# A change to a kernel

A Trainium2 kernel in raw Bass. Each change is traced through the code before it is run; then its result is given, and at the end why.

## The inputs

From the reference program:

~~~python
kernel_name = 'mk_cond_resid_d2_seqx_r2_4a87ed'
_drawn_inputs = setup_inputs
def setup_inputs(seed: int=0):
    np.random.seed(seed)
    _w = jnp.asarray
    def _rec_inputs():
        import jax
        import jax.numpy as jnp
        _rk = jax.random.key(seed)
        x = -0.000125 + 0.9999 * jax.random.normal(jax.random.fold_in(_rk, 1), (4, 1024, 512), jnp.float32)
        _lenS = 1024 - jax.random.randint(jax.random.fold_in(_rk, 7), (4,), 0, max(1, 1024 // 4) + 1, jnp.int32)
        _lenS2 = 1024 - jax.random.randint(jax.random.fold_in(_rk, 8), (4,), 0, max(1, 1024 // 4) + 1, jnp.int32)
        cond_1024 = 0.00513981 + 1.0024 * jax.random.normal(jax.random.fold_in(_rk, 11), (4, 512), jnp.float32)
        return (x, cond_1024)
    x, cond_1024 = _rec_inputs()
    def _L0_cond_setup():
        import jax, jax.numpy as jnp
        import numpy as np
        IN_FEATURES = 512
        OUT_FEATURES = 512
        BATCH = 32
        SEQ = 512
        EPS = 1e-08
        key = jax.random.key(seed)
        k1, k2, k3 = jax.random.split(key, 3)
        Efou = jax.random.normal(k1, (BATCH, SEQ, IN_FEATURES), dtype=jnp.float32)
        y = jax.random.normal(k2, (BATCH, IN_FEATURES), dtype=jnp.float32)
        weight = jax.random.normal(k3, (IN_FEATURES, OUT_FEATURES), dtype=jnp.float32)
        return {'Efou': Efou, 'y': y, 'weight': weight}
    _L0_cond_all = _L0_cond_setup()
    _L0_cond_in = {k: v for k, v in _L0_cond_all.items() if k in ('weight',)}
    del _L0_cond_all
    def _L1_cond_setup():
        import jax, jax.numpy as jnp
        import numpy as np
        D, HS, HE, E, K = (512, 1024, 512, 8, 2)
        B, T = (4, 512)
        N_SHARED = 1
        key = jax.random.key(seed)
        ks = jax.random.split(key, 9)
        g = lambda k, shape, s: jax.random.normal(k, shape, jnp.float32) * s
        return {'x': g(ks[0], (B, T, D), 1.0), 't_emb': g(ks[1], (B, D), 1.0), 'router_W': g(ks[2], (2 * D, E), 0.01), 'router_bias': jnp.zeros((E,), jnp.float32), 'w1': g(ks[3], (D, HS), 0.02), 'w3': g(ks[4], (D, HS), 0.02), 'w2': g(ks[5], (HS, D), 0.02), 'W1e': g(ks[6], (E, D, HE), 0.02), 'W2e': g(ks[7], (E, HE, D), 0.02)}
    _L1_cond_all = _L1_cond_setup()
    _L1_cond_in = {k: v for k, v in _L1_cond_all.items() if k in ('router_W', 'router_bias', 'w1', 'w3', 'w2', 'W1e', 'W2e')}
    del _L1_cond_all
    return {'x': x, 'cond_1024': cond_1024, 'L0_cond_weight': _L0_cond_in['weight'], 'L1_cond_router_W': _L1_cond_in['router_W'], 'L1_cond_router_bias': _L1_cond_in['router_bias'], 'L1_cond_w1': _L1_cond_in['w1'], 'L1_cond_w3': _L1_cond_in['w3'], 'L1_cond_w2': _L1_cond_in['w2'], 'L1_cond_W1e': _L1_cond_in['W1e'], 'L1_cond_W2e': _L1_cond_in['W2e']}
def setup_inputs(seed=0):
    import zlib
    import numpy as np
    out = dict(_drawn_inputs(seed))
    spreads = {'L1_cond_router_bias': (0.0, 0.769)}
    factors = {'L1_cond_router_W': 19.985}
    for name, (base, spread) in spreads.items():
        noise = np.random.default_rng([zlib.crc32(name.encode()), seed]).standard_normal(out[name].shape)
        drawn = base * np.exp(spread * noise) if base else spread * noise
        out[name] = jnp.asarray(drawn.astype(out[name].dtype))
    for name, factor in factors.items():
        out[name] = (out[name] * factor).astype(out[name].dtype)
    return out
~~~

## The kernel

This version passes the check below. Parts that the changes do not touch are left out, as marked.

~~~python
import numpy as np
import concourse.bass as bass
from concourse import mybir
from concourse.alu_op_type import AluOpType as ALU
from contextlib import ExitStack
FP32 = mybir.dt.float32
FP32R = mybir.dt.float32r
INT32 = mybir.dt.int32
ACT = mybir.ActivationFunctionType
AX = mybir.AxisListType
P = 128
BATCH, SEQ, D = 4, 1024, 512
TOK = BATCH * SEQ
DC = D // P
HS = 1024
HC = HS // P
HE = 512
E = 8
K = 2
BLK = 512
NBLK = TOK // BLK
SUB = BLK // P
NT = TOK // P
RING = 4
TILES = K * TOK // P + E - 1
PAIR = 2
PADDED = -(-TILES // PAIR) * PAIR
SLOTS = PADDED * P
TURNS = TILES // RING
PADROWS = P
Q = 32
PADS = (SLOTS - K * TOK) // P
ROW = D + 2
XB = 4
EPS = 1e-8
THIRD = 1.0 / 3.0
PIECE = 1024
HALF = DC * D
EP = E * 2 * HALF // PIECE
WRING = 4
HRING = 2 * WRING
KIB = 1024
C_ID, C_TRI, C_ONE, C_THR, C_REV, C_TIX, C_END = 0, 128, 256, 384, 416, 424, 424 + TILES
def piece_at(n, hc):
    if isinstance(n, int) and n < 2:
        half, m = HC // 2 * n, hc
    elif hc % 2 == 0:
        half, m = HC // 4 * (n + 2), hc // 2
    else:
        return None
    return half * 2 + m, half + m // 2, half + (m + 1) // 2, m % 2
def shared_moe_kernel(nc, xT, w0, condT, router_w, router_b, shared_w, expert_w, consts, tokid, padslots, padrows, out):
    ctx = ExitStack()
    with ctx:
        base = -(-nc.sbuf_base // 128) * 128
        def sb(name, shape, dt, kib):
            return nc.alloc_sbuf_tensor_at(name, [P] + shape, dt, offset=base + int(kib * KIB))
        def sem(name):
            return ctx.enter_context(nc.semaphore(name))
        x1t = sb("x1t", [2, DC, BLK], FP32, 0)
        w13h = sb("w13h", [HC, 2, DC, P], FP32R, 16)
        w13l = sb("w13l", [HC, 2, DC, P], FP32R, 48)
        wmh = sb("wmh", [2, DC, D], FP32R, 80)
        wml = sb("wml", [2, DC, D], FP32R, 96)
        w2h = wmh[:, :, :, :].rearrange("p b c n -> p (b c) n")
        w2l = wml[:, :, :, :].rearrange("p b c n -> p (b c) n")
        xin = sb("xin", [2, DC, BLK], FP32, 144)
# ... lines 68 to 70 left out
        xh = sb("xh", [2, DC, BLK], FP32R, 128)
        xl = sb("xl", [2, DC, BLK], FP32R, 112)
# ... lines 73 to 83 left out
        w0sq = sb("w0sq", [DC, D], FP32, 160)
# ... lines 85 to 90 left out
        w0s = sb("w0s", [DC, D], FP32, 184)
# ... lines 92 to 96 left out
        def small(name, shape, dt=FP32):
            n = 1
            for s in shape:
                n *= s
            t = sb(name, shape, dt, at[0])
            at[0] += -(-n * 4 // 32) * 32 / KIB
            assert base + at[0] * KIB <= nc.sbuf_usable_end
            return t
# ... lines 105 to 110 left out
        mod = small("mod", [DC, BATCH])
        modsq = small("modsq", [DC, BATCH])
        dvar = small("dvar", [DC, BATCH])
        dtmp = small("dtmp", [DC, BATCH])
        dsc = small("dsc", [DC, BATCH])
        rconst = small("rconst", [BATCH, E])
        score = small("score", [NT, E])
# ... lines 118 to 128 left out
        s32 = small("s32", [8, NT])
        pairs = [ctx.enter_context(nc.psum_tensor(f"banks{2 * i}", [P, 2, 512], FP32)) for i in range(4)]
        bank = [pairs[i // 2][:, i % 2, :] for i in range(8)]
        lin_ps, log_ps, misc_ps = bank[0:2], pairs[2], bank[6]
        a_ps, b_ps, o_ps = bank[0:2], bank[2:4], bank[4:8]
        rank_ps = bank[0]
        ht_ps, h_ps, y_ps = bank[0:2], bank[2:4], bank[6:8]
        x1t_d = nc.dram_tensor("x1t_d", [NBLK, P, DC, BLK], FP32)
        x1_d = nc.dram_tensor("x1_d", [TOK, D], FP32)
        xs_d = nc.dram_tensor("xs_d", [SLOTS, ROW], FP32)
        we_d = nc.dram_tensor("we_d", [EP, P, 2, PIECE], FP32R)
        xs_rec = xs_d[0:SLOTS, D:ROW].rearrange("(t p) c -> p t c", p=P).bitcast(INT32)
        small_in = sem("small_in")
        cond_in = sem("cond_in")
        w0_in = [sem(f"w0_in{k}") for k in range(2)]
        pads_in = sem("pads_in")
        xin_in = [sem(f"xin_in{j}") for j in range(2)]
        wraw_in = [sem(f"wraw_in{j}") for j in range(2)]
        xh_ready, xl_ready = sem("xh_ready"), sem("xl_ready")
        wmh_ready, wml_ready = sem("wmh_ready"), sem("wml_ready")
        prep = sem("prep")
        misc_done = sem("misc_done")
        root = sem("root")
        lin_done = sem("lin_done")
        x1t_done = sem("x1t_done")
# ... lines 154 to 157 left out
        w_high, w_split = sem("w_high"), sem("w_split")
        logit_done, score_done = sem("logit_done"), sem("score_done")
# ... lines 160 to 184 left out
        def _(sp):
            for j in range(2):
                sp.sem_inc(x1t_out[j], 16)
                sp.sem_inc(ehl_out[j], 16)
            sp.dma_start(cnd[:, :, :], condT).then_inc(cond_in, 16)
            for k in range(2):
                sp.dma_start(w0s[:, :, k * D // 2:(k + 1) * D // 2], w0[:, :, k * D // 2:(k + 1) * D // 2]).then_inc(w0_in[k], 16)
            sp.dma_start(rw[:, :, :], router_w).then_inc(small_in, 16)
            sp.dma_start(xin[:, 0], xT[0]).then_inc(xin_in[0], 16)
            sp.dma_start(cst[:, :], consts).then_inc(small_in, 16)
            sp.dma_start(rb[:, :], router_b).then_inc(small_in, 16)
            sp.dma_start(tid[:, :], tokid).then_inc(small_in, 16)
            sp.dma_start(xin[:, 1], xT[1]).then_inc(xin_in[1], 16)
            for j in range(2):
                sp.dma_start(wraw[:, j, :], shared_w[j]).then_inc(wraw_in[j], 16)
            sp.dma_start(out[TOK:TOK + PADROWS, :], padrows).then_inc(pads_in, 16)
            for n in range(NBLK):
                j = n % 2
                sp.wait_ge(xh_ready, 4 * n + 4)
                sp.wait_ge(x1t_done, 4 * n + 4 + 2)
                if n < NBLK - 2:
                    sp.dma_start(xin[:, j], xT[n + 2]).then_inc(xin_in[j], 16)
                else:
                    sp.wait_ge(x1t_out[j], 16 + 16)
                    sp.dma_start(xin[:, j], x1t_d[j]).then_inc(xin_in[j], 16)
                sp.dma_start(x1t_d[n], x1t[:, j]).then_inc(x1t_out[j], 16)
                sp.wait_ge(w_split, n + 1)
                sp.dma_start(wraw[:, j, :], shared_w[n + 2]).then_inc(wraw_in[j], 16)
# ... lines 213 to 219 left out
            def load_res(n):
                sp.wait_ge(o_done, 4 * n)
                sp.wait_ge(x1_out, 16 * (P // Q) * (n + 1))
                sp.dma_start(xres[:, :, :], x1_d[bass.ds(n * BLK, BLK), :].rearrange("(s p) d -> p s d", p=P)).then_inc(xres_in, 16)
            def store_out(n):
                sp.wait_ge(o_done, 4 * n + 4)
                sp.dma_start(out[bass.ds(n * BLK, BLK), :].rearrange("(s p) d -> p s d", p=P), outst[:, :, :]).then_inc(out_stored, 16)
            def store_x1(n):
                sp.wait_ge(x1_turned, DC * (n + 1))
                for g in range(P // Q):
                    sp.dma_start(x1_d[n * BLK:(n + 1) * BLK, g * P:(g + 1) * P].rearrange("(a t) d -> t a d", t=Q),
                                 x1tok[g * Q:(g + 1) * Q].rearrange("p a c n -> p a (c n)")).then_inc(x1_out, 16)
            def load_x1t(n, j):
                sp.wait_ge(xh_ready, 4 * (NBLK + n + 1))
                sp.wait_ge(xl_ready, 4 * (NBLK + n + 1))
                sp.wait_ge(x1_turned, DC * (n + 1))
                sp.dma_start(xin[:, j], x1t_d[bass.ds(n + 2, 1)].rearrange("a p c t -> p (a c) t")).then_inc(xin_in[j], 16)
            def move_piece(n, hc):
                q, _, half, j = piece_at(n, hc)
                if q + 1 < EP:
                    sp.wait_ge(ehl_out[1 - j], 16 * half + 16)
                    sp.dma_start(eraw[:, 1 - j, 1], expert_w[q + 1]).then_inc(er_in[1 - j], 16)
                sp.wait_ge(el_ready, q + 1)
                sp.dma_start(we_d[q].rearrange("p s n -> p (s n)").bitcast(FP32), ehl[:, j].bitcast(FP32)).then_inc(ehl_out[j], 16)
            for n in range(NBLK - 2):
                for hc in range(HC):
                    if piece_at(n, hc):
                        move_piece(n, hc)
                    if n == 0 and hc == 0:
                        store_x1(0)
                    if hc == 1:
                        if n:
                            store_out(n - 1)
                        load_res(n)
                    if hc == 5:
                        store_x1(n + 1)
                        load_x1t(n, n % 2)
            def table(row_, r, most):
                return sp.value_load(loads[0:1, row_, r:r + 1], min_val=0, max_val=most)
            def load_weight(i, e, place):
                sp.dma_start(we[:, place, i % 2].rearrange("p a h s c n -> p (a h) (s c n)").bitcast(FP32),
                             we_d[bass.ds(e * 4 + i % 2 * 2, 2)].rearrange("h p s n -> p h (s n)").bitcast(FP32)).then_inc(we_in[i % HRING], 16)
            def load_in_parts(i, e, place):
                for q in range(4):
                    sp.dma_start(we[:, bass.ds(place, 1), i % 2, q // 2, q % 2].rearrange("p a c n -> p (a c n)").bitcast(FP32),
                                 we_d[bass.ds(e * 4 + i % 2 * 2 + q // 2, 1), :, q % 2].rearrange("a p n -> p (a n)").bitcast(FP32)).then_inc(we_in[i % HRING], 16)
                    sp.wait_ge(we_in[i % HRING], 16 + 16 * (q + 1))
                sp.sem_inc(weights_in, 1)
            def weight_loaded(i):
                sp.wait_ge(we_in[i % HRING], 16 * (i // HRING) + 16)
                sp.sem_inc(weights_in, 1)
# ... lines 271 to 308 left out
        def _(pe):
            pe.sem_inc(lin_done, 1)
            pe.sem_inc(mm2_done, 1)
            for o in range(DC):
                if o % 2 == 0:
                    pe.wait_ge(prep, 3 + o // 2)
                for c in range(DC):
                    last = pe.matmul(misc_ps[:, o * BATCH:(o + 1) * BATCH], w0sq[:, c, o * P:(o + 1) * P], modsq[:, c, :],
                                     start=(c == 0), stop=(c == DC - 1))
            last.then_inc(misc_done, 1)
            def condition_logits():
                pe.wait_ge(prep, 5)
                pe.wait_ge(small_in, 64)
                for c in range(DC):
                    last = pe.matmul(misc_ps[:, 16:16 + BATCH * E], ones, condp[:, c].rearrange("p b e -> p (b e)"),
                                     start=(c == 0), stop=(c == DC - 1))
                last.then_inc(misc_done, 1)
            def linear(n, wb, j):
                for o in range(DC):
                    pe.wait_ge(x1t_done, 4 * n + o + 1)
                    for c in range(DC):
                        if o == 0:
                            pe.wait_ge(xl_ready, 4 * n + c + 1)
                        w_hi, w_lo = wmh[:, wb, c, o * P:(o + 1) * P], wml[:, wb, c, o * P:(o + 1) * P]
                        pe.matmul(lin_ps[o % 2][:, :], w_hi, xh[:, j, c, :], start=(c == 0), stop=False)
                        pe.matmul(lin_ps[o % 2][:, :], w_hi, xl[:, j, c, :], start=False, stop=False)
                        last = pe.matmul(lin_ps[o % 2][:, :], w_lo, xh[:, j, c, :], start=False, stop=(c == DC - 1))
                    last.then_inc(lin_done, 1)
            def logits(n, j):
                for o in range(DC):
                    pe.wait_ge(x1t_done, 4 * n + o + 1 + 2)
                    for s in range(SUB):
                        last = pe.matmul(log_ps[s * Q:(s + 1) * Q, n // 4, n % 4 * P:(n % 4 + 1) * P], rwide[:, o * E:o * E + Q],
                                         x1t[:, j, o, s * P:(s + 1) * P], start=(o == 0), stop=(o == DC - 1))
                last.then_inc(log_done, 1)
            for n in range(NBLK):
                if n % 2 == 0:
                    pe.wait_ge(wml_ready, DC * (n // 2 + 1))
                linear(n, n // 2 % 2, n % 2)
                if n:
                    logits(n - 1, (n - 1) % 2)
                else:
                    condition_logits()
            logits(NBLK - 1, 1)
            def up(n, hc, j):
                q = HC * n + hc
                if hc == 0:
                    pe.wait_ge(xl_ready, 4 * (NBLK + n + 1))
                pe.wait_ge(gm_done, q + 1)
                for ps, m in ((a_ps, 0), (b_ps, 1)):
                    for c in range(DC):
                        w_hi, w_lo = w13h[:, hc, m, c, :], w13l[:, hc, m, c, :]
                        pe.matmul(ps[hc % 2][:, :], w_hi, xh[:, j, c, :], start=(c == 0), stop=False)
                        pe.matmul(ps[hc % 2][:, :], w_hi, xl[:, j, c, :], start=False, stop=False)
                        last = pe.matmul(ps[hc % 2][:, :], w_lo, xh[:, j, c, :], start=False, stop=(c == DC - 1))
                last.then_inc(ab_done, 1)
            def down(n, hc):
                q = HC * n + hc
                pe.wait_ge(gl_ready, q + 1)
                if hc == 0:
                    pe.wait_ge(o_done, 4 * n)
                k = hc % 2
                for s in range(SUB):
                    g_hi, g_lo = gh[:, k, s * P:(s + 1) * P], gl[:, k, s * P:(s + 1) * P]
                    pe.matmul(o_ps[s][:, :], g_hi, w2h[:, hc, :], start=(hc == 0), stop=False)
                    pe.matmul(o_ps[s][:, :], g_hi, w2l[:, hc, :], start=False, stop=False)
                    last = pe.matmul(o_ps[s][:, :], g_lo, w2h[:, hc, :], start=False, stop=(hc == HC - 1))
                last.then_inc(down_done, 1)
            def shared_block(n, j):
                for hc in range(HC):
                    up(n, hc, j)
                    if hc:
                        down(n, hc - 1)
                    else:
                        down(n - 1, HC - 1)
            pe.wait_ge(w_split, HC)
            pe.wait_ge(x1t_done, DC * NBLK + 2)
            up(0, 0, 0)
            pe.wait_ge(logit_done, 1)
            for hc in range(1, HC):
                up(0, hc, 0)
                pe.wait_ge(w_split, HC + 1 + (hc - 1) // 2)
                down(0, hc - 1)
            for hc in range(HC):
                if hc == 5:
# ... lines 394 to 407 left out
            def transpose_h(t, k):
                pe.wait_ge(hid_done, t + 1 + 2)
                pe.wait_ge(hidt_done, t + 1)
                for c in range(DC):
                    last = pe.transpose(ht_ps[k % 2][:, c * P:(c + 1) * P], hid[:, k % 2, c * P:(c + 1) * P], ident)
                last.then_inc(th_done, 1)
            def product(ps, high, low, place, m):
                for c in range(DC):
                    w_hi, w_lo = (we[:, bass.ds(place, 1), m, c // 2, part, c % 2, :].rearrange("p a n -> p (a n)") for part in range(2))
                    pe.matmul(ps, high[:, c, :], w_hi, start=(c == 0), stop=False)
                    pe.matmul(ps, high[:, c, :], w_lo, start=False, stop=False)
                    last = pe.matmul(ps, low[:, c, :], w_hi, start=False, stop=(c == DC - 1))
                return last
            def expert_of(t):
                return (pe.value_load(turn_of[0:1, bass.ds(t, 1)], min_val=0, max_val=E - 1),
                        pe.value_load(place_of[0:1, bass.ds(t, 1)], min_val=0, max_val=WRING - 1))
            def matmul1(t, k):
                turn, place = expert_of(t)
                pe.wait_ge(weights_in, 2 * turn + 1)
                pe.wait_ge(xgt_done, t + 1 + 2)
                pe.wait_ge(hid_done, t + 1)
                product(h_ps[k % 2][:, :], xgth[:, k % 2], xgtl[:, k % 2], place, 0).then_inc(mm1_done, 1)
            def matmul2(t, k):
                turn, place = expert_of(t)
                pe.wait_ge(weights_in, 2 * turn + 2)
                pe.wait_ge(hidt_done, t + 1 + 2)
                pe.wait_ge(ys_done, t + 1)
                product(y_ps[k % 2][:, :], hidth[:, k % 2], hidtl[:, k % 2], place, 1).then_inc(mm2_done, 1)
# ... lines 436 to 453 left out
        @block.scalar
        def _(act):
            act.sem_inc(hid_done, 2)
            def x_high(j, c):
                act.activation(xh[:, j, c, :], xin[:, j, c, :], ACT.Copy).then_inc(xh_ready, 1)
            def weight_high(b):
                if b > 1:
                    act.wait_ge(lin_done, 2 * DC * (b - 1) + 1)
                for c in range(DC):
                    act.activation(wmh[:, b % 2, c, :], w0s[:, c, :], ACT.Copy,
                                   scale=mod[:, c, b:b + 1]).then_inc(wmh_ready, 1)
            for k in range(2):
                act.wait_ge(w0_in[k], 16)
            act.wait_ge(prep, 1)
            weight_high(0)
            act.wait_ge(xin_in[0], 16)
            for c in range(DC):
                x_high(0, c)
            act.wait_ge(prep, 6)
            act.activation(dtmp[:, :, :], dvar[:, :, :], ACT.Sqrt).then_inc(root, 1)
            for n in range(NBLK):
                act.wait_ge(xin_in[(n + 1) % 2], 16 * ((n + 1) // 2) + 16)
                act.wait_ge(lin_done, DC * n + 1)
                for c in range(DC):
                    x_high((n + 1) % 2, c)
                if n % 2 == 0 and n + 2 < NBLK:
                    weight_high(n // 2 + 1)
                act.wait_ge(wraw_in[n % 2], 16 * (n // 2) + 16)
                act.activation(w13h[:, n].rearrange("p m c n -> p (m c n)"), wraw[:, n % 2, :], ACT.Copy).then_inc(w_high, 1)
            def w2_high(g):
                act.wait_ge(wraw_in[g % 2], 16 * ((HC + g) // 2) + 16)
                act.wait_ge(lin_done, DC * NBLK + 1)
                act.activation(w2h[:, 2 * g:2 * g + 2, :].rearrange("p b n -> p (b n)"), wraw[:, g % 2, :],
                               ACT.Copy).then_inc(w_high, 1)
            w2_high(0)
            act.wait_ge(logit_done, 1)
            act.activation(score[:, :, :], score[:, :, :], ACT.Sigmoid).then_inc(score_done, 1)
            def gate(n, hc):
                act.wait_ge(ab_done, HC * n + hc + 1)
                act.activation(sil[:, hc % 2, :], a_ps[hc % 2][:, :], ACT.Silu).then_inc(sil_done, 1)
            def hidden_high(n, hc):
                act.wait_ge(gm_done, HC * n + hc + 1 + 2)
                act.activation(gh[:, hc % 2, :], gm[:, hc % 2, :], ACT.Copy).then_inc(gh_ready, 1)
            def next_high(n, hc, j, turn):
                if hc == 2:
                    act.wait_ge(xin_in[(j + 1) % 2], 16 * turn + 16)
                    act.wait_ge(ab_done, HC * n)
                if 2 <= hc < 2 + DC:
                    x_high((j + 1) % 2, hc - 2)
            def piece_high(n, hc):
                if piece_at(n, hc):
                    _, half, _, j = piece_at(n, hc)
                    act.wait_ge(er_in[j], 16 * half + 16)
                    act.activation(ehl[:, j, 0], eraw[:, j, 1], ACT.Copy).then_inc(eh_ready, 1)
            def block_steps(n, j, turn, pieces=True):
                for hc in range(HC):
                    gate(n, hc)
                    if turn is not None:
                        next_high(n, hc, j, turn)
                    hidden_high(n, hc)
                    if pieces:
                        piece_high(n, hc)
            for hc in range(HC):
                gate(0, hc)
                next_high(0, hc, 0, NBLK // 2)
                hidden_high(0, hc)
                if hc in (0, 2, 4):
                    w2_high(1 + hc // 2)
# ... lines 522 to 527 left out
            def load_rows(t, k, turn):
                j = k // PAIR % 2
                for g in range(P // Q):
                    act.dma_start(xg[g * Q:(g + 1) * Q, k % RING:k % RING + PAIR].rearrange("p t a n -> p (t a) n"),
                                  xs_d[bass.ds(t * P, PAIR * P), g * P:(g + 1) * P].rearrange("(a r) d -> r a d", r=Q)).then_inc(xg_in[j], 16)
            block_steps(NBLK - 1, 1, None, False)
            def take_x(t, k):
                act.wait_ge(xturn_done, t + 1)
                act.activation(xgth[:, k % 2], xgt[:, k % 2], ACT.Copy).then_inc(xgth_done, 1)
# ... lines 537 to 553 left out
        def _(dve):
            steps = [0]
            def then(ins):
                steps[0] += 1
                ins.then_inc(step, 1)
                dve.wait_ge(step, steps[0])
# ... lines 560 to 564 left out
            dve.wait_ge(cond_in, 16)
            dve.tensor_scalar(mod[:, :, :], cnd[:, :, :], float(np.float32(1.0) / np.sqrt(np.float32(D))), None, ALU.mult).then_inc(prep, 1)
            dve.wait_ge(prep, 1)
            dve.tensor_tensor(modsq[:, :, :], mod[:, :, :], mod[:, :, :], ALU.mult).then_inc(prep, 1)
            for k in range(2):
                half = slice(k * D // 2, (k + 1) * D // 2)
                dve.wait_ge(w0_in[k], 16)
                dve.tensor_tensor(w0sq[:, :, half], w0s[:, :, half], w0s[:, :, half], ALU.mult).then_inc(prep, 1)
            def x_low(m, j, c):
                dve.wait_ge(xh_ready, DC * m + c + 1)
                dve.tensor_tensor(xl[:, j, c, :], xin[:, j, c, :], xh[:, j, c, :].bitcast(FP32), ALU.subtract).then_inc(xl_ready, 1)
            def weight_low(b, c):
                dve.wait_ge(wmh_ready, DC * b + c + 1)
                dve.scalar_tensor_tensor(wml[:, b % 2, c, :], w0s[:, c, :], mod[:, c, b:b + 1],
                                         wmh[:, b % 2, c, :].bitcast(FP32), ALU.mult, ALU.subtract).then_inc(wml_ready, 1)
            for c in range(DC):
                weight_low(0, c)
            for c in range(DC):
                x_low(0, 0, c)
            dve.wait_ge(small_in, 64)
            dve.tensor_tensor(condp[:, :, :, :], cnd[:, :, :].unsqueeze(3).to_broadcast([P, DC, BATCH, E]),
                              rw[:, DC:2 * DC, :].unsqueeze(2).to_broadcast([P, DC, BATCH, E]), ALU.mult).then_inc(prep, 1)
            dve.wait_ge(misc_done, 1)
            dve.tensor_scalar(dvar[:, :, :].rearrange("p c b -> p (c b)"), misc_ps[:, 0:DC * BATCH], EPS, None,
                              ALU.add).then_inc(prep, 1)
            dve.wait_ge(root, 1)
            then(dve.reciprocal(dsc[:, :, :], dtmp[:, :, :]))
            then(dve.tensor_tensor(dtmp[:, :, :], dsc[:, :, :], dsc[:, :, :], ALU.mult))
            then(dve.tensor_tensor(dtmp[:, :, :], dtmp[:, :, :], dvar[:, :, :], ALU.mult))
            then(dve.tensor_scalar(dtmp[:, :, :], dtmp[:, :, :], -0.5, 1.5, ALU.mult, ALU.add))
            then(dve.tensor_tensor(dsc[:, :, :], dsc[:, :, :], dtmp[:, :, :], ALU.mult))
            for n in range(NBLK):
                j = n % 2
                for o in range(DC):
                    dve.wait_ge(lin_done, DC * n + o + 1 + 1)
                    if o == 0:
                        dve.wait_ge(x1t_out[j], 16 * (n // 2) + 16)
                        if n > 1:
                            dve.wait_ge(log_done, n - 1)
                    dve.scalar_tensor_tensor(x1t[:, j, o, :], lin_ps[o % 2][:, :], dsc[:, o, n // 2:n // 2 + 1],
                                             xin[:, j, o, :], ALU.mult, ALU.add).then_inc(x1t_done, 1)
                    if j == 0 and n + 2 < NBLK:
                        weight_low(n // 2 + 1, o)
                    for c in (range(o, o + 1) if n == 0 else ((), (), (0,), (1, 2, 3))[o]):
                        x_low(n + 1, (n + 1) % 2, c)
                dve.wait_ge(w_high, n + 1)
                w_hi = w13h[:, n].rearrange("p m c n -> p (m c n)").bitcast(FP32)
                dve.tensor_tensor(w13l[:, n].rearrange("p m c n -> p (m c n)"), wraw[:, j, :], w_hi, ALU.subtract).then_inc(w_split, 1)
            def w2_low(g):
                dve.wait_ge(w_high, HC + g + 1)
                dve.tensor_tensor(w2l[:, 2 * g:2 * g + 2, :].rearrange("p b n -> p (b n)"), wraw[:, g % 2, :],
                                  w2h[:, 2 * g:2 * g + 2, :].rearrange("p b n -> p (b n)").bitcast(FP32),
                                  ALU.subtract).then_inc(w_split, 1)
            w2_low(0)
            dve.wait_ge(misc_done, 2)
            then(dve.tensor_copy(rconst[:, :, :].rearrange("p b e -> p (b e)"), misc_ps[:, 16:16 + BATCH * E]))
            dve.wait_ge(log_done, NBLK)
            for half in range(2):
                then(dve.transpose(logq[:, half * NT // 2:(half + 1) * NT // 2, :].rearrange("p t e -> p (t e)"), log_ps[:, half, :]))
            dve.tensor_tensor(score[:, :, :].rearrange("p (b t) e -> p b t e", b=BATCH),
                              logq[:, :, 0:E].rearrange("p (b t) e -> p b t e", b=BATCH),
                              rconst[:, :, :].unsqueeze(2).to_broadcast([P, BATCH, NT // BATCH, E]), ALU.add).then_inc(logit_done, 1)
            def product(n, hc):
                dve.wait_ge(sil_done, HC * n + hc + 1)
                dve.scalar_tensor_tensor(gm[:, hc % 2, :], sil[:, hc % 2, :], THIRD, b_ps[hc % 2][:, :], ALU.mult, ALU.mult).then_inc(gm_done, 1)
            def hidden_low(n, hc):
                dve.wait_ge(gh_ready, HC * n + hc + 1)
                dve.tensor_tensor(gl[:, hc % 2, :], gm[:, hc % 2, :], gh[:, hc % 2, :].bitcast(FP32), ALU.subtract).then_inc(gl_ready, 1)
# ... lines 633 to 640 left out
            def turn_x1(n, j, c):
                if c == 0:
                    if isinstance(n, int) and n < 2:
                        if n:
                            dve.wait_ge(x1_out, 16 * (P // Q) * n)
                    else:
                        dve.wait_ge(out_stored, 16 * (n - 1))
                dve.transpose(x1tok[:, :, c, :], xin[:, j, c, :].rearrange("p (a t) -> p a t", t=Q)).then_inc(x1_turned, 1)
            def block_step(n, hc, j, more):
                product(n, hc)
                if more and 2 <= hc < 2 + DC:
                    x_low(NBLK + n + 1, (j + 1) % 2, hc - 2)
                hidden_low(n, hc)
                if more and hc in (4, 5):
                    turn_x1(n + 1, (j + 1) % 2, 2 * hc - 8)
                    turn_x1(n + 1, (j + 1) % 2, 2 * hc - 7)
            def row(r, shape=(NT, E), dt=None):
                v = rt[:, r, :] if dt is None else rt[:, r, :].bitcast(dt)
                return v.rearrange("p (a b) -> p a b", b=shape[1])
            def per_tile(v):
                return v.unsqueeze(2).to_broadcast([P, NT, E])
            def per_expert(v):
                return v.unsqueeze(1).to_broadcast([P, NT, E])
            SEL, KEY, CHOICE, MASK = 0, 1, (2, 3), 4
# ... lines 665 to 694 left out
            WITHIN, TOTAL, PING, PONG, POS = 0, 1, 5, 6, 7
            def scan_tiles():
                src = TOTAL
                for d, dst in ((1, PING), (2, PONG), (4, PING), (8, PONG), (16, PING)):
                    dve.tensor_copy(row(dst)[:, 0:d, :], row(src)[:, 0:d, :])
                    then(dve.tensor_tensor(row(dst)[:, d:NT, :], row(src)[:, d:NT, :], row(src)[:, 0:NT - d, :], ALU.add))
                    src = dst
# ... lines 702 to 738 left out
            def slot_rows():
                for k in range(K):
                    then(dve.tensor_tensor(row(PONG), row(CHOICE[k]), row(POS), ALU.mult))
                    then(dve.tensor_reduce(s32[:, 0, :], row(PONG), AX.X, ALU.add))
                    then(dve.tensor_copy(sadr[:, k, :], s32[:, 0, :]))
                    dve.sem_inc(sadr_done, 1)
# ... lines 745 to 764 left out
                def pick(row_, wanted, values):
                    then(dve.tensor_tensor(match, turn.unsqueeze(1).to_broadcast([P, E, E]),
                                           wanted.unsqueeze(2).to_broadcast([P, E, E]), ALU.is_equal))
                    then(dve.tensor_tensor(match, match, values.unsqueeze(1).to_broadcast([P, E, E]), ALU.mult))
                    then(dve.tensor_reduce(o8[:, 5, :], match, AX.X, ALU.add))
                    return dve.tensor_copy(loads[:, row_, :], o8[:, 5, :])
# ... lines 771 to 786 left out
            def piece_low(n, hc):
                if piece_at(n, hc):
                    q, _, _, j = piece_at(n, hc)
                    dve.wait_ge(eh_ready, q + 1)
                    dve.tensor_tensor(ehl[:, j, 1], eraw[:, j, 1], ehl[:, j, 0].bitcast(FP32), ALU.subtract).then_inc(el_ready, 1)
            for hc in range(HC):
                block_step(0, hc, 0, True)
                if hc == 0:
                    for c in range(DC):
                        turn_x1(0, 0, c)
                if hc in (0, 2, 4):
                    w2_low(1 + hc // 2)
                if hc == 5:
                    dve.wait_ge(score_done, 1)
                    then(dve.tensor_tensor(row(SEL), score[:, :, :], per_expert(rb[:, :]), ALU.add))
                if hc == 6:
# ... lines 803 to 840 left out
            def turn_x(t, k, turn):
                if k % PAIR == 0:
                    dve.wait_ge(xg_in[k // PAIR % 2], 16 * (P // Q) * (turn + 1))
                dve.transpose(xgt[:, k % 2].rearrange("p c (a r) -> p a c r", r=Q),
                              xg[:, k % RING].rearrange("p a (c n) -> p a c n", n=Q)).then_inc(xturn_done, 1)
            def take_x(t, k):
                dve.wait_ge(xgth_done, t + 1)
                dve.tensor_tensor(xgtl[:, k % 2], xgt[:, k % 2], xgth[:, k % 2].bitcast(FP32), ALU.subtract).then_inc(xgt_done, 1)
            def take_h(t, k):
                dve.wait_ge(hidth_done, t + 1)
                dve.tensor_tensor(hidtl[:, k % 2].rearrange("p c n -> p (c n)"), ht_ps[k % 2][:, :],
                                  hidth[:, k % 2].rearrange("p c n -> p (c n)").bitcast(FP32), ALU.subtract).then_inc(hidt_done, 1)
            def take_y(t, k, reused=True):
                dve.wait_ge(mm2_done, t + 1 + 1)
                if reused:
                    for h in range(2):
                        dve.wait_ge(added[h], 16 * (t + 1 - RING))
                dve.tensor_scalar(ys[:, k % RING, :], y_ps[k % 2][:, :], slot[:, bass.ds(t, 1), 1].bitcast(FP32), None,
                                  ALU.mult).then_inc(ys_done, 1)
# ... lines 860 to 888 left out
        def _(pool):
            IO = bass.IndirectOffsetOnAxis
            def load_row(i):
                n, a = i // SUB, i % SUB
                if a == 0:
                    pool.wait_ge(x1_out, 16 * (P // Q) * (n + 1))
                pool.dma_start(xrow[:, i % XB, 0:D],
                               x1_d[n * BLK:(n + 1) * BLK, :].rearrange("(s a t) d -> a s t d", a=SUB, t=Q)[a]).then_inc(xrow_in[i % XB], 16)
            def put_row(i, k):
                b, turn = i % XB, i // XB
                if k == 0:
                    pool.wait_ge(xrow_in[b], 16 * turn + 16)
                else:
                    pool.wait_ge(xrow_out[b], 16 * (K * turn + k))
                pool.tensor_copy(xrow[:, b, D:ROW].bitcast(INT32), rec[:, k, i, :]).then_inc(rec_put, 1)
                pool.wait_ge(rec_put, K * (i - i % 2) + 2 * k + i % 2 + 1)
                pool.indirect_dma_start(xs_d[:, :], IO(sadr[:, k, i:i + 1], 0), xrow[:, b, :], None).then_inc(xrow_out[b], 16)
            def row_free(i):
                pool.wait_ge(xrow_out[i % XB], 16 * K * (i // XB + 1))
            pool.wait_ge(tables_done, 3)
            pool.wait_ge(sadr_done, K)
            pool.wait_ge(pad_done, 1)
            pool.dma_start(xrow[:, XB - 1, 0:D], padrows).then_inc(zero_in, 16)
            pool.dma_start(xrow[:, XB - 1, D:ROW].bitcast(INT32), padslots[:, 0:2]).then_inc(zero_in, 16)
            for i in range(XB - 1):
                load_row(i)
            pool.wait_ge(zero_in, 32)
            for g in range(PADS):
                if g:
                    pool.wait_ge(pad_out, 16 * g)
                pool.indirect_dma_start(xs_d[:, :], IO(padr[:, g:g + 1], 0), xrow[:, XB - 1, :], None).then_inc(pad_out, 16)
            pool.wait_ge(pad_out, 16 * PADS)
            load_row(XB - 1)
            for i in range(0, NT, 2):
                for k in range(K):
                    put_row(i, k)
                    put_row(i + 1, k)
                for m in (i, i + 1):
                    if m + XB < NT:
                        row_free(m)
                        load_row(m + XB)
            pool.wait_ge(halved, 2)
            out_half = out.rearrange("t (h d) -> (t h) d", h=2)
            def scatter(t):
                pool.wait_ge(ys_done, t + 1 + 2)
                for h in range(2):
                    if t:
                        pool.wait_ge(added[h], 16 * t)
                    pool.indirect_dma_start(out_half, IO(row2[:, h, t:t + 1], 0), ys[:, t % RING, h * D // 2:(h + 1) * D // 2], None,
                                            compute_op=ALU.add).then_inc(added[h], 16)
            pool.wait_ge(out_stored, 16 * NBLK)
            for t in range(TILES):
                scatter(t)
def _by_partition(a, chunks):
    a = a.reshape(*a.shape[:-2], chunks, P, a.shape[-1])
    return np.ascontiguousarray(np.swapaxes(a, -3, -2))
# ... lines 945 to 956 left out
def kernel(**inputs):
# ... lines 958 to 960 left out
    xT = a["x"].reshape(NBLK, BLK, D).transpose(0, 2, 1)
# ... lines 962 to 980 left out
    args = {n: nc.dram_tensor(n, v.shape, mybir.dt.from_np(v.dtype), kind="ExternalInput").ap() for n, v in arrays.items()}
    out = nc.dram_tensor("out", (TOK + PADROWS, D), FP32, kind="ExternalOutput").ap()
# ... lines 983 to 986 left out
~~~

## The check

Each version is built for the chip and then run in the instruction-level simulator with its race detector on. The run must end, and the outputs must be finite and agree with the reference within bounds. A version can fail by a data race, a semaphore race, a deadlock, NaN or inf, wrong values, a read of memory that it has not written, or a refusal by the build. The simulator fills memory that was never written with NaN and refuses most reads of bytes that still belong to an earlier tile. The race detector takes semaphore waits and drains, with what follows from them, as order. Queue order serves between TensorE's matmuls and transposes, except in the row-tile case below; on another engine it does not order a compute instruction's write after an earlier compute instruction's read, whatever the distance. It also counts as data races, when nothing orders them, two engines on one PSUM bank and 32-partition quadrant, reads included; two matmuls from different row tiles of one tiling mode into one bank and quadrant; and two Pool instructions in which different Q7 cores both read or both write the same 16 partitions, the cores being counted from each operand's start partition. A wait on an engine's compute instruction covers its earlier compute instructions. Most reads of SBUF or PSUM bytes last written under another tensor's name are refused, padding included.

## Change 1, to the kernel above

~~~diff
--- before.py
+++ after.py
@@ -129,7 +129,7 @@
         s32 = small("s32", [8, NT])
         pairs = [ctx.enter_context(nc.psum_tensor(f"banks{2 * i}", [P, 2, 512], FP32)) for i in range(4)]
         bank = [pairs[i // 2][:, i % 2, :] for i in range(8)]
-        lin_ps, log_ps, misc_ps = bank[0:2], pairs[2], bank[6]
+        lin_ps, log_ps, misc_ps = bank[0:4] + bank[7:8], pairs[2], bank[6]
         a_ps, b_ps, o_ps = bank[0:2], bank[2:4], bank[4:8]
         rank_ps = bank[0]
         ht_ps, h_ps, y_ps = bank[0:2], bank[2:4], bank[6:8]
@@ -140,7 +140,9 @@
         xs_rec = xs_d[0:SLOTS, D:ROW].rearrange("(t p) c -> p t c", p=P).bitcast(INT32)
         small_in = sem("small_in")
         cond_in = sem("cond_in")
-        w0_in = [sem(f"w0_in{k}") for k in range(2)]
+        w0_in = [sem(f"w0_in{c}") for c in range(DC)]
+        x0_in = [sem(f"x0_in{c}") for c in range(DC)]
+        square_done = sem("square_done")
         pads_in = sem("pads_in")
         xin_in = [sem(f"xin_in{j}") for j in range(2)]
         wraw_in = [sem(f"wraw_in{j}") for j in range(2)]
@@ -187,10 +189,10 @@
                 sp.sem_inc(x1t_out[j], 16)
                 sp.sem_inc(ehl_out[j], 16)
             sp.dma_start(cnd[:, :, :], condT).then_inc(cond_in, 16)
-            for k in range(2):
-                sp.dma_start(w0s[:, :, k * D // 2:(k + 1) * D // 2], w0[:, :, k * D // 2:(k + 1) * D // 2]).then_inc(w0_in[k], 16)
+            for c in range(DC):
+                sp.dma_start(w0s[:, c, :], w0[:, c, :]).then_inc(w0_in[c], 16)
+            sp.sem_inc(xin_in[0], 16)
             sp.dma_start(rw[:, :, :], router_w).then_inc(small_in, 16)
-            sp.dma_start(xin[:, 0], xT[0]).then_inc(xin_in[0], 16)
             sp.dma_start(cst[:, :], consts).then_inc(small_in, 16)
             sp.dma_start(rb[:, :], router_b).then_inc(small_in, 16)
             sp.dma_start(tid[:, :], tokid).then_inc(small_in, 16)
@@ -245,11 +247,12 @@
                 for hc in range(HC):
                     if piece_at(n, hc):
                         move_piece(n, hc)
-                    if n == 0 and hc == 0:
+                    if n == 0 and hc == 1:
                         store_x1(0)
-                    if hc == 1:
-                        if n:
-                            store_out(n - 1)
+                    if n == 0 and hc == 2:
+                        load_res(0)
+                    if n and hc == 1:
+                        store_out(n - 1)
                         load_res(n)
                     if hc == 5:
                         store_x1(n + 1)
@@ -309,30 +312,45 @@
         def _(pe):
             pe.sem_inc(lin_done, 1)
             pe.sem_inc(mm2_done, 1)
-            for o in range(DC):
-                if o % 2 == 0:
-                    pe.wait_ge(prep, 3 + o // 2)
-                for c in range(DC):
-                    last = pe.matmul(misc_ps[:, o * BATCH:(o + 1) * BATCH], w0sq[:, c, o * P:(o + 1) * P], modsq[:, c, :],
-                                     start=(c == 0), stop=(c == DC - 1))
-            last.then_inc(misc_done, 1)
+            def demodulation():
+                pe.wait_ge(prep, 2)
+                pe.wait_ge(square_done, DC)
+                for o in range(DC):
+                    for c in range(DC):
+                        last = pe.matmul(misc_ps[:, o * BATCH:(o + 1) * BATCH], w0sq[:, c, o * P:(o + 1) * P], modsq[:, c, :],
+                                         start=(c == 0), stop=(c == DC - 1))
+                last.then_inc(misc_done, 1)
             def condition_logits():
-                pe.wait_ge(prep, 5)
+                pe.wait_ge(prep, 3)
                 pe.wait_ge(small_in, 64)
                 for c in range(DC):
                     last = pe.matmul(misc_ps[:, 16:16 + BATCH * E], ones, condp[:, c].rearrange("p b e -> p (b e)"),
                                      start=(c == 0), stop=(c == DC - 1))
                 last.then_inc(misc_done, 1)
-            def linear(n, wb, j):
+            def part(n, o, c, j):
+                ps = lin_ps[(DC * n + o) % 5][:, :]
+                w_hi, w_lo = wmh[:, 0, c, o * P:(o + 1) * P], wml[:, 0, c, o * P:(o + 1) * P]
+                pe.matmul(ps, w_hi, xh[:, j, c, :], start=(c == 0), stop=False)
+                pe.matmul(ps, w_hi, xl[:, j, c, :], start=False, stop=False)
+                return pe.matmul(ps, w_lo, xh[:, j, c, :], start=False, stop=(c == DC - 1))
+            def first_linear():
+                for c in range(DC):
+                    pe.wait_ge(wml_ready, c + 1)
+                    pe.wait_ge(xl_ready, c + 1)
+                    for o in range(DC):
+                        last = part(0, o, c, 0)
+                        if c == DC - 1:
+                            last.then_inc(lin_done, 1)
+                    if c == DC - 2:
+                        demodulation()
+            def linear(n, j):
                 for o in range(DC):
-                    pe.wait_ge(x1t_done, 4 * n + o + 1)
+                    if DC * n + o >= 5:
+                        pe.wait_ge(x1t_done, DC * n + o - 5 + 1 + 2)
                     for c in range(DC):
                         if o == 0:
                             pe.wait_ge(xl_ready, 4 * n + c + 1)
-                        w_hi, w_lo = wmh[:, wb, c, o * P:(o + 1) * P], wml[:, wb, c, o * P:(o + 1) * P]
-                        pe.matmul(lin_ps[o % 2][:, :], w_hi, xh[:, j, c, :], start=(c == 0), stop=False)
-                        pe.matmul(lin_ps[o % 2][:, :], w_hi, xl[:, j, c, :], start=False, stop=False)
-                        last = pe.matmul(lin_ps[o % 2][:, :], w_lo, xh[:, j, c, :], start=False, stop=(c == DC - 1))
+                        last = part(n, o, c, j)
                     last.then_inc(lin_done, 1)
             def logits(n, j):
                 for o in range(DC):
@@ -341,15 +359,11 @@
                         last = pe.matmul(log_ps[s * Q:(s + 1) * Q, n // 4, n % 4 * P:(n % 4 + 1) * P], rwide[:, o * E:o * E + Q],
                                          x1t[:, j, o, s * P:(s + 1) * P], start=(o == 0), stop=(o == DC - 1))
                 last.then_inc(log_done, 1)
-            for n in range(NBLK):
-                if n % 2 == 0:
-                    pe.wait_ge(wml_ready, DC * (n // 2 + 1))
-                linear(n, n // 2 % 2, n % 2)
-                if n:
-                    logits(n - 1, (n - 1) % 2)
-                else:
-                    condition_logits()
-            logits(NBLK - 1, 1)
+            first_linear()
+            condition_logits()
+            for n in range(1, NBLK):
+                linear(n, n % 2)
+                logits(n - 1, (n - 1) % 2)
             def up(n, hc, j):
                 q = HC * n + hc
                 if hc == 0:
@@ -381,12 +395,15 @@
                         down(n, hc - 1)
                     else:
                         down(n - 1, HC - 1)
-            pe.wait_ge(w_split, HC)
-            pe.wait_ge(x1t_done, DC * NBLK + 2)
+            pe.wait_ge(w_split, 1)
+            pe.wait_ge(x1t_done, DC * NBLK - 1 + 2)
             up(0, 0, 0)
-            pe.wait_ge(logit_done, 1)
+            logits(NBLK - 1, 1)
             for hc in range(1, HC):
+                pe.wait_ge(w_split, hc + 1)
                 up(0, hc, 0)
+                if hc == 1:
+                    pe.wait_ge(logit_done, 1)
                 pe.wait_ge(w_split, HC + 1 + (hc - 1) // 2)
                 down(0, hc - 1)
             for hc in range(HC):
@@ -454,30 +471,25 @@
         @block.scalar
         def _(act):
             act.sem_inc(hid_done, 2)
-            def x_high(j, c):
-                act.activation(xh[:, j, c, :], xin[:, j, c, :], ACT.Copy).then_inc(xh_ready, 1)
-            def weight_high(b):
-                if b > 1:
-                    act.wait_ge(lin_done, 2 * DC * (b - 1) + 1)
-                for c in range(DC):
-                    act.activation(wmh[:, b % 2, c, :], w0s[:, c, :], ACT.Copy,
-                                   scale=mod[:, c, b:b + 1]).then_inc(wmh_ready, 1)
-            for k in range(2):
-                act.wait_ge(w0_in[k], 16)
-            act.wait_ge(prep, 1)
-            weight_high(0)
-            act.wait_ge(xin_in[0], 16)
+            def x_high(j, c, scale=1.0):
+                act.activation(xh[:, j, c, :], xin[:, j, c, :], ACT.Copy, scale=scale).then_inc(xh_ready, 1)
             for c in range(DC):
-                x_high(0, c)
-            act.wait_ge(prep, 6)
-            act.activation(dtmp[:, :, :], dvar[:, :, :], ACT.Sqrt).then_inc(root, 1)
+                act.dma_start(xin[:, 0, c, :], xT[0, :, c, :]).then_inc(x0_in[c], 16)
+            act.wait_ge(prep, 2)
+            act.activation(dtmp[:, :, :], modsq[:, :, :], ACT.Sqrt).then_inc(root, 1)
+            for c in range(DC):
+                act.wait_ge(w0_in[c], 16)
+                act.activation(wmh[:, 0, c, :], w0s[:, c, :], ACT.Copy).then_inc(wmh_ready, 1)
+                act.wait_ge(x0_in[c], 16)
+                x_high(0, c, mod[:, c, 0:1])
             for n in range(NBLK):
                 act.wait_ge(xin_in[(n + 1) % 2], 16 * ((n + 1) // 2) + 16)
                 act.wait_ge(lin_done, DC * n + 1)
                 for c in range(DC):
-                    x_high((n + 1) % 2, c)
-                if n % 2 == 0 and n + 2 < NBLK:
-                    weight_high(n // 2 + 1)
+                    x_high((n + 1) % 2, c, mod[:, c, (n + 1) // 2:(n + 1) // 2 + 1] if n + 1 < NBLK else 1.0)
+                if n == 0:
+                    act.wait_ge(prep, 4)
+                    act.activation(dtmp[:, :, :], dvar[:, :, :], ACT.Sqrt).then_inc(root, 1)
                 act.wait_ge(wraw_in[n % 2], 16 * (n // 2) + 16)
                 act.activation(w13h[:, n].rearrange("p m c n -> p (m c n)"), wraw[:, n % 2, :], ACT.Copy).then_inc(w_high, 1)
             def w2_high(g):
@@ -486,8 +498,6 @@
                 act.activation(w2h[:, 2 * g:2 * g + 2, :].rearrange("p b n -> p (b n)"), wraw[:, g % 2, :],
                                ACT.Copy).then_inc(w_high, 1)
             w2_high(0)
-            act.wait_ge(logit_done, 1)
-            act.activation(score[:, :, :], score[:, :, :], ACT.Sigmoid).then_inc(score_done, 1)
             def gate(n, hc):
                 act.wait_ge(ab_done, HC * n + hc + 1)
                 act.activation(sil[:, hc % 2, :], a_ps[hc % 2][:, :], ACT.Silu).then_inc(sil_done, 1)
@@ -515,6 +525,9 @@
                         piece_high(n, hc)
             for hc in range(HC):
                 gate(0, hc)
+                if hc == 1:
+                    act.wait_ge(logit_done, 1)
+                    act.activation(score[:, :, :], score[:, :, :], ACT.Sigmoid).then_inc(score_done, 1)
                 next_high(0, hc, 0, NBLK // 2)
                 hidden_high(0, hc)
                 if hc in (0, 2, 4):
@@ -566,28 +579,26 @@
             dve.tensor_scalar(mod[:, :, :], cnd[:, :, :], float(np.float32(1.0) / np.sqrt(np.float32(D))), None, ALU.mult).then_inc(prep, 1)
             dve.wait_ge(prep, 1)
             dve.tensor_tensor(modsq[:, :, :], mod[:, :, :], mod[:, :, :], ALU.mult).then_inc(prep, 1)
-            for k in range(2):
-                half = slice(k * D // 2, (k + 1) * D // 2)
-                dve.wait_ge(w0_in[k], 16)
-                dve.tensor_tensor(w0sq[:, :, half], w0s[:, :, half], w0s[:, :, half], ALU.mult).then_inc(prep, 1)
             def x_low(m, j, c):
                 dve.wait_ge(xh_ready, DC * m + c + 1)
                 dve.tensor_tensor(xl[:, j, c, :], xin[:, j, c, :], xh[:, j, c, :].bitcast(FP32), ALU.subtract).then_inc(xl_ready, 1)
-            def weight_low(b, c):
-                dve.wait_ge(wmh_ready, DC * b + c + 1)
-                dve.scalar_tensor_tensor(wml[:, b % 2, c, :], w0s[:, c, :], mod[:, c, b:b + 1],
-                                         wmh[:, b % 2, c, :].bitcast(FP32), ALU.mult, ALU.subtract).then_inc(wml_ready, 1)
+            def scaled_low(m, c):
+                dve.wait_ge(xh_ready, DC * m + c + 1)
+                dve.scalar_tensor_tensor(xl[:, m % 2, c, :], xin[:, m % 2, c, :], mod[:, c, m // 2:m // 2 + 1],
+                                         xh[:, m % 2, c, :].bitcast(FP32), ALU.mult, ALU.subtract).then_inc(xl_ready, 1)
             for c in range(DC):
-                weight_low(0, c)
+                dve.wait_ge(wmh_ready, c + 1)
+                dve.tensor_tensor(wml[:, 0, c, :], w0s[:, c, :], wmh[:, 0, c, :].bitcast(FP32), ALU.subtract).then_inc(wml_ready, 1)
+                scaled_low(0, c)
             for c in range(DC):
-                x_low(0, 0, c)
+                scaled_low(1, c)
             dve.wait_ge(small_in, 64)
             dve.tensor_tensor(condp[:, :, :, :], cnd[:, :, :].unsqueeze(3).to_broadcast([P, DC, BATCH, E]),
                               rw[:, DC:2 * DC, :].unsqueeze(2).to_broadcast([P, DC, BATCH, E]), ALU.mult).then_inc(prep, 1)
             dve.wait_ge(misc_done, 1)
             dve.tensor_scalar(dvar[:, :, :].rearrange("p c b -> p (c b)"), misc_ps[:, 0:DC * BATCH], EPS, None,
                               ALU.add).then_inc(prep, 1)
-            dve.wait_ge(root, 1)
+            dve.wait_ge(root, 2)
             then(dve.reciprocal(dsc[:, :, :], dtmp[:, :, :]))
             then(dve.tensor_tensor(dtmp[:, :, :], dsc[:, :, :], dsc[:, :, :], ALU.mult))
             then(dve.tensor_tensor(dtmp[:, :, :], dtmp[:, :, :], dvar[:, :, :], ALU.mult))
@@ -601,12 +612,13 @@
                         dve.wait_ge(x1t_out[j], 16 * (n // 2) + 16)
                         if n > 1:
                             dve.wait_ge(log_done, n - 1)
-                    dve.scalar_tensor_tensor(x1t[:, j, o, :], lin_ps[o % 2][:, :], dsc[:, o, n // 2:n // 2 + 1],
+                    dve.scalar_tensor_tensor(x1t[:, j, o, :], lin_ps[(DC * n + o) % 5][:, :], dsc[:, o, n // 2:n // 2 + 1],
                                              xin[:, j, o, :], ALU.mult, ALU.add).then_inc(x1t_done, 1)
-                    if j == 0 and n + 2 < NBLK:
-                        weight_low(n // 2 + 1, o)
-                    for c in (range(o, o + 1) if n == 0 else ((), (), (0,), (1, 2, 3))[o]):
-                        x_low(n + 1, (n + 1) % 2, c)
+                    for c in (() if n == 0 else ((), (), (0,), (1, 2, 3))[o]):
+                        if n + 1 < NBLK:
+                            scaled_low(n + 1, c)
+                        else:
+                            x_low(n + 1, (n + 1) % 2, c)
                 dve.wait_ge(w_high, n + 1)
                 w_hi = w13h[:, n].rearrange("p m c n -> p (m c n)").bitcast(FP32)
                 dve.tensor_tensor(w13l[:, n].rearrange("p m c n -> p (m c n)"), wraw[:, j, :], w_hi, ALU.subtract).then_inc(w_split, 1)
@@ -791,9 +803,9 @@
                     dve.tensor_tensor(ehl[:, j, 1], eraw[:, j, 1], ehl[:, j, 0].bitcast(FP32), ALU.subtract).then_inc(el_ready, 1)
             for hc in range(HC):
                 block_step(0, hc, 0, True)
-                if hc == 0:
-                    for c in range(DC):
-                        turn_x1(0, 0, c)
+                if hc < 2:
+                    turn_x1(0, 0, 2 * hc)
+                    turn_x1(0, 0, 2 * hc + 1)
                 if hc in (0, 2, 4):
                     w2_low(1 + hc // 2)
                 if hc == 5:
@@ -905,6 +917,9 @@
                 pool.indirect_dma_start(xs_d[:, :], IO(sadr[:, k, i:i + 1], 0), xrow[:, b, :], None).then_inc(xrow_out[b], 16)
             def row_free(i):
                 pool.wait_ge(xrow_out[i % XB], 16 * K * (i // XB + 1))
+            for c in range(DC):
+                pool.wait_ge(w0_in[c], 16)
+                pool.tensor_tensor(w0sq[:, c, :], w0s[:, c, :], w0s[:, c, :], ALU.mult).then_inc(square_done, 1)
             pool.wait_ge(tables_done, 3)
             pool.wait_ge(sadr_done, K)
             pool.wait_ge(pad_done, 1)
~~~

### Trace

1. The hunks in order.
- PSUM names: `lin_ps` goes from banks 0-1 to banks 0,1,2,3,7. `log_ps` stays on 4-5 and `misc_ps` on 6.
- Semaphores: `w0_in` becomes four, and `x0_in[4]` and `square_done` are new.
- SP prologue: w0 is loaded by chunk, and xin block 0 is replaced by `sp.sem_inc(xin_in[0], 16)`.
- SP block 0: `store_x1(0)` moves to hc 1 and `load_res(0)` to hc 2.
- PE: `demodulation` moves inside `first_linear`, the prep thresholds change, and the linear loop rotates over five banks. `condition_logits` follows `first_linear`, and the last `logits` follows `up(0, 0, 0)`.
- ACT: xin block 0 DMAs, an extra Sqrt on `modsq`, unscaled `wmh`, scaled `xh`, and Sigmoid moved to hc 1.
- DVE: w0sq is dropped, and `scaled_low` replaces `weight_low`. `scaled_low(1, c)` runs before the loop, the root threshold is 2, and turn_x1(0) is split over hc 0 and 1.
- Pool: writes w0sq in four pieces.

2. xin block 0. ACT issues `xin[:, 0, c, :]` from `xT[0, :, c, :]` on `x0_in[c]` and waits 16 before `x_high(0, c, ...)`. DVE `scaled_low(0, c)` waits `xh_ready` c+1, so it follows the load. Does the bare increment of `xin_in[0]` confuse a wait? The first wait on it is ACT at n=1, for 16*1+16 = 32, which needs the bare 16 plus the full load of xT[2]. At n=7 the wait is 80: the bare 16 plus the loads issued at n=0,2,4,6. The counts agree, and value 16 is never used as a signal.

3. Pool w0sq. Pool reads w0s after `w0_in[c]` 16 and writes SBUF only, fp32 with two SBUF inputs, which is legal. PE reads w0sq after `square_done` 4 and modsq after prep 2. The Pool loop has no dependence on later work, so PE is released.

4. Extra Sqrt into `dtmp`. Could the second ACT write collide with the first? The second waits prep 4 (dvar). That follows misc_done 1, which follows PE's wait on wml_ready, which follows wmh_ready from ACT instructions issued after the first Sqrt. The two writes are ordered. DVE waits root 2 before the reciprocal, so it reads the second value.

5. Prep numbering. The increments are mod 1, modsq 2, condp 3, dvar 4. ACT waits 4 for dvar, and `condition_logits` waits 3 for condp. Each threshold names the value it consumes.

6. Lin banks. Index i = 4n+o uses i%5. Index 4 (n=1, o=0) is bank 7, still unused. Index 5 is bank 0 and waits x1t_done 5-5+1+2 = 3, the first real x1t result counted after the offset of 2. Index 31 is bank 1 and waits 29, so index 26 has been read. In `first_linear` the four groups are in banks 0-3, open together but in separate banks. The zero region of one start flag is its own bank, as the Trainium skill's PSUM page has it, so no group clears another.

7. The misc bank. Both uses of bank 6 must be listed.
- `demodulation` writes columns 0:16 and ends with misc_done 1, issued after c=2 of `first_linear`.
- DVE waits `misc_done` 1, then reads `misc_ps[:, 0:DC * BATCH]` into dvar, incrementing prep to 4.
- `condition_logits` writes `misc_ps[:, 16:16 + BATCH * E]`, columns 16:48 of the same bank on all four quadrants.

Which wait keeps the second PE write away from the DVE read? After demodulation PE passes `wml_ready` 4 and `xl_ready` 4 (c=3), then `prep` 3 and `small_in` 64. DVE signals wml_ready 4, xl_ready 4 and condp (prep 3) all before the dvar instruction. None of them covers dvar, and small_in is DMA only.

8. Is the reverse order given, the read after the condition matmuls? DVE waits misc_done 1, and the condition group raises it to 2. Value 1 is met by demodulation alone, so neither direction is ordered. In the old code `linear(0)` stood between the two, and its o=2 waited `x1t_done` 3. That is the first x1t result, which DVE issues after dvar. The new first linear has no x1t_done wait, so the removed wait took that order with it. Columns are disjoint, but the Trainium skill's PSUM page says a collision is by bank and 32-partition quadrant, reads against TensorE writes included, whatever the columns. In time the c=3 matmuls may usually cover the short read, but elapsed time is not an order.

9. xh and xl reuse. ACT at n waits lin_done 4n+1, so linear(n-1) has finished before its xh half is rewritten. DVE writes xl for n+1 at o=2 of iteration n, after lin_done 4n+4, again past linear(n-1). `scaled_low(1, c)` writes a fresh half.

10. Progress of the prologue. DVE's `scaled_low(1, c)` needs xh_ready 5-8. ACT gives these at n=0 after lin_done 1, which PE's own `sem_inc` provides. ACT's prep 4 wait comes after those four, so no cycle forms.

11. Tail of the linear phase. `up(0, 0, 0)` uses banks 0 and 2. x1t_done 33 covers indices up to 30, and index 31 sits in bank 1. `up(0, 1, 0)` uses banks 1 and 3 after `logits(7)` has waited x1t_done 34. `down(0, 0)` enters banks 4-7 after logit_done, which follows the reads of log_ps and misc_ps. Index 29 in bank 7 was read earlier.

12. Sigmoid at hc 1. ACT gate(0, 0) needs up(0, 0) only. DVE needs log_done 8, which PE gives before up(0, 1). DVE asks score_done at hc 5. No cycle.

13. x1 turning. `store_x1(0)` waits x1_turned 4, reached at DVE hc 1. `load_x1t(0, 0)` also waits 4 before overwriting xin half 0. `load_res(0)` waits x1_out 64, after the store is issued. This holds.

14. Weighing. The arithmetic is sound: the modulation moved from weights to x, and no blocked wait was found. One fault remains: PE's condition matmuls and DVE's dvar read share bank 6 on every quadrant with no order in either direction. The absence of order holds on every schedule and comes early in the run. The forecast is a data race on the misc bank.

Verdict before the run: it fails with a data race (chance of passing: 7 in 100).

### Result

The version failed with a data race.

~~~text
PsumBankConflict: PSUM bank conflict (core 0): DVE READ(banks6) and the earlier PE WRITE(banks6) both use PSUM bank 6, partitions 0-31, and nothing orders them: the earlier instruction is PE instruction #67 and engine DVE is only synchronized with PE instructions through #52.
Prior Instruction I-1173 :  PE Matmult out=[dt.float32@banks6_set+16:[[1024, 128], [1, 32]]] in=[dt.float32@condp_74_set+64:[[128, 128], [1, 32]], dt.float32@cst_83_set+256:[[495, 128], [1, 128]]] start_tensor_calc=False stop_tensor_calc=False tile_size=(128, 128) tile_position=(0, 0) 
Current Instruction I-4957 : DVE TensorScalarPtr wait:S[misc_done]>=1 out=[dt.float32@dvar_89_set:[[16, 128], [1, 16]]] in=[dt.float32@banks6_set:[[1024, 128], [1, 16]], 0.00000001] op0=AluOpType.add reverse0=False op1=AluOpType.bypass reverse1=False apply_transpose=False is_tensor_scalar_addr=False is_scalar_tensor_tensor=False is_tensor_tensor_scan=False negate_second_output=False  update:S[prep]++1
~~~

## Trying a fix

Steps 7 and 8 found this: PE instruction #67 is a condition matmul, `banks6_set+16`; DVE's read is the `dvar` line, which `misc_done` >= 1 orders only through #52. `condition_logits` must wait for `dvar`, prep 4; that threshold orders the pair and keeps the PE sequence.

~~~diff
--- before.py
+++ after.py
@@ -322,5 +322,5 @@
                 last.then_inc(misc_done, 1)
             def condition_logits():
-                pe.wait_ge(prep, 3)
+                pe.wait_ge(prep, 4)
                 pe.wait_ge(small_in, 64)
                 for c in range(DC):
~~~

Count 4 on prep comes only from the `dvar` instruction, so its read of bank 6 ends before the condition group starts, and condp at 3 is covered too. No cycle forms: `dvar` needs misc_done 1, small_in 64 and xh_ready up to 8, none of which needs the condition matmuls. The later `rconst` read still waits for misc_done 2. The remaining risk is a second fault the first one hid, likely in overlays on lines left out. Chance of passing: 87 in 100.

The patched version passed the check.

The run confirms that prep 4 orders the pair and that no second fault stops this check; the patched version was not run on a chip. The wait cures the fault and undoes no part of the change. It gives up overlap: PE's condition matmuls, and `linear(1)` behind them, now stay behind DVE's `dvar` read. Raising DVE's own `misc_done` wait before `dvar` to 2 would order the two the other way round; that was not run.

## Why change 1 failed

The deciding rule, that two engines on one bank and quadrant need an order even at disjoint columns, comes from the check. The Trainium skill's PSUM page reports the same on trn2, with an error status and wrong read data. Before the change, PE's `x1t_done` 3 wait in `linear(0)` gave the order. A chip would be harmed whenever the accesses overlap; not run.

The trace in hindsight. The forecast was right, and steps 7 and 8 decided it. One guess in step 8 misleads: "the c=3 matmuls may usually cover the short read". After raising `xl_ready` 4, DVE still runs four `scaled_low(1, c)` and `condp`, and the `prep` 3 that releases the condition matmuls comes immediately before `dvar`. The other counts hold on recount: 80 in step 2, 29 in step 6, 33 and 34 in step 11. The patched version passed, which supports steps 2 to 6 and 9 to 13 under this check.

To carry over. When a matmul group is moved, or waits before it are removed, list the waits that the old order gave it. For each access by another engine to the same PSUM bank and 32-partition quadrant, check that it is still ordered with the group, in one direction or the other, even at disjoint columns.
